# A change to a kernel

A Trainium2 kernel in raw Bass. Each change is traced through the code before it is run; then its result is given, and at the end why.

## The inputs

From the reference program:

~~~python
kernel_name = 'mk_xattn_ffn_d1_seqx_r8_81d914'
~~~

The reference program's inputs, by name, type and shape:

~~~text
x: float32 [8, 56, 128]
ctx_1024: float32 [8, 1500, 128]
mask_BxS_ik0: int32 [8, 56]
L0_xattn_Wq: float32 [128, 1024]
L0_xattn_Wkv: float32 [128, 2048]
L0_xattn_Wout: float32 [1024, 128]
L0_xattn_bout: float32 [128]
L0_ffn_w1: float32 [8, 128, 512]
L0_ffn_b1: float32 [8, 512]
L0_ffn_w2: float32 [8, 512, 128]
L0_ffn_b2: float32 [8, 128]
~~~

## The kernel

This version passes the check below. Parts that the changes do not touch are left out, as marked.

~~~python
from contextlib import ExitStack
import concourse.bass as bass
from concourse import mybir
F32 = mybir.dt.float32
F32R = mybir.dt.float32r
I32 = mybir.dt.int32
ALU = mybir.AluOpType
ACT = mybir.ActivationFunctionType
AX = mybir.AxisListType
HEADS = 16
DIM_HEAD = 64
SCALE = DIM_HEAD ** -0.5
MASK_NEG = 1000000.0
LN_EPS = 1e-5
GELU_CUBIC = 0.044715
GELU_SLOPE = 2.0 * (2.0 / 3.141592653589793) ** 0.5
P = 128
class Batch:
    def __init__(self, i, off):
        self.i, self.off, self.parity = i, off, off % 2
    def at(self, c, k):
        if self.i is None:
            return c * self.off + k
        return self.i * (2 * c) + (c * self.off + k)
    def later(self, n):
        return Batch(self.i, self.off + n)
    def pick(self, t):
        return t[:, self.off, :] if self.i is None else t[:, bass.ds(self.at(1, 0), 1), :].rearrange("p a q -> p (a q)")
class Tally:
    def __init__(self, per_round, rounds):
        self.per_round, self.rounds, self.n, self.i, self.start = per_round, rounds, 0, None, 0
    def enter(self, i):
        self.i, self.start = i, self.n
    def leave(self):
        assert self.n - self.start == self.per_round, (self.n - self.start, self.per_round)
        self.i, self.n = None, self.start + self.per_round * self.rounds
    def value(self, n=None):
        n = self.n if n is None else n
        return n if self.i is None else self.i * self.per_round + n
    def add(self):
        self.n += 1
        return self.value()
def wait(eng, sem, value):
    if not isinstance(value, int) or value > 0:
        eng.wait_ge(sem, value)
def xattn_ffn(nc, x_pairs, ctx, ctx_t, mask_q, wq_t, wk_t, wv_t, w_out, b_out, w1, b1_t, w2, b2, out):
    B, N, D = out.shape
    M = ctx.shape[1]
    E, _, FF = w1.shape
    TM = 12
    MT = M // TM
    Q = HEADS * N
    QT = Q // P
    CH = Q // 2
    KM = 3
    MC = M // KM
    PAIRS = B // 2
    ROUNDS = PAIRS - 1
    FT = FF // P
    HP = HEADS // 2
    TOK = 64
    RING = 3
    assert D == P and MT * TM == M and QT * P == Q and MC * KM == M and E == B and TM % RING == 0
    REFINE_AT, ATT_N_AT, CTX_HI_AT, Z_AT = (4, 1), (4, 2), (3, 2), (7, 1)
    CTXT_HI_AT = [(0, 1), (1, 1), (2, 1)]
    MAX_AT = [
        [(1, 1), (1, 2), (2, 0), (2, 1), (2, 2), (4, 0), (4, 1), (4, 2), (5, 0), (5, 2), (6, 0), (6, 1), (6, 2), (7, 0), (7, 2), (8, 1), (9, 0), (9, 1), (9, 2), (10, 0), (10, 1)],
        [(1, 1), (1, 2), (2, 0), (2, 1), (2, 2), (4, 0), (4, 1), (4, 2), (5, 0), (5, 2), (6, 0), (6, 1), (6, 2), (7, 0), (7, 2), (8, 1), (9, 0), (9, 1), (9, 2), (10, 0), (10, 1)],
    ]
    SUM_AT, Y_AT, ZT_AT, HID_AT, OUT_AT = (3, 0), (5, 1), (8, 0), (8, 2), (11, 2)
    SUM_DRAINED = (3, 2)
    XNT_MAXIMA = 5
    LATE_QUERIES = 3
    FOLD_AT = [(3, 0), (3, 1), (3, 2), (4, 0)]
    SHIFT_AT = (0, 1)
    SEEDED = TM - 2
    assert all(len(m) == QT * KM and SHIFT_AT < m[0] for m in MAX_AT)
    FIRST_JOBS = 2 + 2 * QT * KM + 2 + 4
    ROUND_JOBS = 2 * (QT * KM + 2 + 2) + 4
    with ExitStack() as stack:
        def sb(name, shape, dt=F32):
            return stack.enter_context(nc.sbuf_tensor(name, shape, dt))
        def sem(name):
            return stack.enter_context(nc.semaphore(name))
        ctx_raw = sb("ctx_raw", [P, TM, D])
        ctxt_raw = sb("ctxt_raw", [P, M])
        ctx_hi = sb("ctx_hi", [P, 2, TM, D], F32R)
        ctx_lo = sb("ctx_lo", [P, 2, TM, D], F32R)
        ctxt_hi = sb("ctxt_hi", [P, 2, M], F32R)
        ctxt_lo = sb("ctxt_lo", [P, 2, M], F32R)
        qk = sb("qk", [P, B, Q])
        qk_hi = sb("qk_hi", [P, 2, Q], F32R)
        qk_lo = sb("qk_lo", [P, 2, Q], F32R)
        ex = sb("ex", [P, RING, Q])
# ... lines 95 to 98 left out
        shift_row = sb("shift_row", [P, Q])
        chunk_max = sb("chunk_max", [P, KM, QT])
        row_max = sb("row_max", [P, 3, QT])
        att = sb("att", [P, Q])
# ... lines 103 to 135 left out
        ident8 = sb("ident8", [P, P])
        ones = sb("ones", [P, P])
        ones_r = sb("ones_r", [P, P], F32R)
        ps_s = stack.enter_context(nc.psum_tensor("ps_s", [P, 2, 2, 512], F32))
        ps_a = stack.enter_context(nc.psum_tensor("ps_a", [P, 2, 512], F32))
        ps_x = stack.enter_context(nc.psum_tensor("ps_x", [P, 2, 512], F32))
# ... lines 142 to 149 left out
        ctx_hi_ready, ctx_lo_ready = sem("ctx_hi_ready"), sem("ctx_lo_ready")
        qk_hi_ready, qk_lo_ready = sem("qk_hi_ready"), sem("qk_lo_ready")
        shift_ready, seeded = sem("shift_ready"), sem("seeded")
        scores_ready, ex_ready, ex_hi_ready, ex_lo_ready = sem("scores_ready"), sem("ex_ready"), sem("ex_hi_ready"), sem("ex_lo_ready")
        ex_summed, pv_done, att_ready = sem("ex_summed"), sem("pv_done"), sem("att_ready")
        job_ready, job_free = sem("job_ready"), sem("job_free")
# ... lines 156 to 158 left out
        gelu_capped, sigmoid_ready = sem("gelu_capped"), sem("sigmoid_ready")
        vec_step, act_step = sem("vec_step"), sem("act_step")
        block = stack.enter_context(nc.Block())
        def half(t):
            return t.rearrange("p (c q) -> p c q", c=2)
        def folded_heads(w, n):
            return w[:, :, :].rearrange("p (j r) d -> p r j d", r=2)[:, n % 2, 4 * (n // 2):4 * (n // 2) + 4, :]
        def tokens_of(first, end):
            return xn_t[:, first:end, :].rearrange("p i (e n) -> p (i e) n", e=2)[:, :, 0:N]
        def later_bank(h):
            return ps_a[:, h % 2, 0:(B - 2) * N].rearrange("p (b n) -> p b n", n=N)
        def new_jobs():
            return Tally(ROUND_JOBS, ROUNDS)
        @block.sync
        def _(sp):
            sp.dma_start(x_tok[:, :, :], x_pairs).then_inc(x_in, 16)
            for half_in, j in zip(wqk_in, (0, HP // 2)):
                for w, w_t in enumerate((wq_t, wk_t)):
                    sp.dma_start(wqk_raw[:, w, j:j + HP // 2], w_t[:, j:j + HP // 2]).then_inc(half_in, 16)
            def load_batch(b):
                n = b.at(1, 0)
                wait(sp, ctxt_lo_ready, b.at(KM, 0))
                sp.dma_start(ctxt_raw[:, :], ctx_t[bass.ds(n, 1), :, :].rearrange("a d m -> d (a m)")).then_inc(ctxt_in, 16)
                wait(sp, ctx_lo_ready, b.at(KM, 0))
                sp.dma_start(ctx_raw[0:MT, :, :], ctx[bass.ds(n, 1), :, :].rearrange("a (t p) d -> p (a t) d", t=TM)).then_inc(ctx_in, 16)
            def load_experts(i):
                sp.dma_start(w1_sb[:, :, :], w1[bass.ds(i * 2, 2), :, :].rearrange("e d f -> d e f")).then_inc(ffn_in, 16)
                for e in range(2):
                    sp.dma_start(w2_sb[:, e, :, :], w2[bass.ds(i * 2 + e, 1), :, :].rearrange("a (t p) d -> p (a t) d", p=P)).then_inc(ffn_in, 16)
            def store_batch(i, e):
                sp.dma_start(out[bass.ds(i * 2 + e, 1), :, :].rearrange("a n d -> (a n) d"),
                             out_sb[TOK * e:TOK * e + N, :]).then_inc(out_stored, 16)
            def store_pair(i, drained):
                sp.wait_ge(job_free, drained)
                for e in range(2):
                    store_batch(i, e)
                sp.wait_ge(out_stored, i * 32 + 32)
            load_batch(Batch(None, 0))
            sp.dma_start(mask_sb[:, :], mask_q).then_inc(small_in, 16)
            sp.dma_start(b1_sb[:, :], b1_t).then_inc(small_in, 16)
            sp.dma_start(b2_sb[:, :, :], b2).then_inc(small_in, 16)
            sp.dma_start(bout_sb[:, :], b_out).then_inc(small_in, 16)
            sp.dma_start(wvo_raw[:, 0], wv_t).then_inc(wvo_in, 16)
            sp.dma_start(wvo_raw[:, 1], w_out).then_inc(wvo_in, 16)
            load_experts(0)
            load_batch(Batch(None, 1))
            load_batch(Batch(None, 2))
            with sp.Fori(0, ROUNDS - 1) as i:
                load_batch(Batch(i, 3))
                load_batch(Batch(i, 4))
                store_pair(i, i * ROUND_JOBS + FIRST_JOBS + ROUND_JOBS)
                load_experts(i + 1)
            load_batch(Batch(None, B - 1))
            store_pair(ROUNDS - 1, FIRST_JOBS + ROUNDS * ROUND_JOBS)
            load_experts(ROUNDS)
            for e, drained in enumerate((2 + 2 + 4, 2 + 2 + 4 + 2 + 4)):
                sp.wait_ge(job_free, FIRST_JOBS + ROUNDS * ROUND_JOBS + drained)
                store_batch(ROUNDS, e)
            sp.wait_ge(out_stored, 32 * PAIRS)
        @block.tensor
        def _(pe):
            jobs = new_jobs()
            def job():
                wait(pe, job_free, jobs.value(jobs.n - 1))
                bank = jobs.n % 2
                jobs.add()
                return ps_x[:, bank, :]
            def fold(bank, raw, n):
                j0, r = 4 * (n // 2), n % 2
                for j in range(j0, j0 + 4):
                    mm = nc.tensor.matmul(bank[:, (j - j0) * P:(j - j0 + 1) * P],
                                          raw[64 * r:64 * r + 64, 0, j, :], raw[64 * r:64 * r + 64, 1, j, :],
                                          start=True, stop=True)
                return mm
            def fold_qk(n):
                wait(pe, fold_drained, n - 1)
                pe.wait_ge(wqk_in[n // 2], 32)
                fold(ps_a[:, n % 2, :], wqk_raw, n).then_inc(fold_filled, 1)
            def fold_vo_job(n):
                bank = job()
                if n == 0:
                    pe.wait_ge(wvo_in, 32)
                fold(bank, wvo_raw, n).then_inc(job_ready, 1)
            def queries(bank, j):
                for k in range(4):
                    mm = nc.tensor.matmul(bank[:, k * 2 * N:(k + 1) * 2 * N].rearrange("p (b n) -> p b n", n=N),
                                          w_qk[:, 4 * j + k, :], tokens_of(0, 1), start=True, stop=True)
                mm.then_inc(qk_filled, 1)
            def later_queries(h):
                wait(pe, later_drained, h - 1)
                nc.tensor.matmul(later_bank(h), w_qk[:, h, :], tokens_of(1, PAIRS), start=True, stop=True).then_inc(later_filled, 1)
            def scores(b, t, between):
                u = b.parity
                seed = t >= 2
                if seed:
                    pe.wait_ge(seeded, b.at(SEEDED, t - 1))
                else:
                    wait(pe, ex_hi_ready, b.at(TM, t - 1))
                if t == 0:
                    if b.i is None and b.off == 0:
                        pe.wait_ge(qk_drained, HEADS // 4)
                    pe.wait_ge(ctxt_lo_ready, b.at(KM, KM))
                    pe.wait_ge(qk_lo_ready, b.at(2, 2))
                rows = slice(t * MT, (t + 1) * MT)
                chunks = [slice(c * CH, (c + 1) * CH) for c in range(2)]
                dst = [ps_s[0:MT, t % 2, c, 0:CH] for c in range(2)]
                for n, (a, q) in enumerate([(ctxt_hi, qk_hi), (ctxt_hi, qk_lo), (ctxt_lo, qk_hi)]):
                    if n == 2:
                        between()
                    for c in range(2):
                        mm = nc.tensor.matmul(dst[c], a[:, u, rows], q[:, u, chunks[c]], start=(n == 0 and not seed),
                                              stop=(n == 2 and seed), skip_group_check=seed)
                if not seed:
                    pe.wait_ge(shift_ready, b.at(1, 1))
                    for c in range(2):
                        mm = shift_rows(dst[c], MT, c, start=False)
                mm.then_inc(scores_ready, 1)
            def shift_rows(dst, rows, c, start):
                diag = shift_diag[:, :, :].rearrange("p t q -> p (t q)")
                return nc.tensor.matmul(dst, ones_r[:, 0:rows], diag[:, c * CH:(c + 1) * CH], start=start, stop=True)
            def probs_ctx(b, t, between=None):
                u = b.parity
                pe.wait_ge(ex_lo_ready, b.at(TM, t + 1))
                if t == 0:
                    pe.wait_ge(ctx_lo_ready, b.at(KM, KM))
                    wait(pe, att_ready, b.at(1, 0))
                    if b.i is None and b.off == 0:
                        pe.wait_ge(later_drained, HEADS)
                terms = [(ctx_hi, ex_hi), (ctx_hi, ex_lo), (ctx_lo, ex_hi)]
                for n, (a, e) in enumerate(terms):
                    if n == 2 and between is not None:
                        between()
                    for c in range(2):
                        mm = nc.tensor.matmul(ps_a[:, c, 0:CH], a[0:MT, u, t, :], e[0:MT, t % RING, c * CH:(c + 1) * CH],
                                              start=(t == 0 and n == 0), stop=(t == TM - 1 and n == 2))
                mm.then_inc(pv_done, 1)
            def max_job(b, k, t):
                bank = job()
                u = b.parity
                nc.tensor.matmul(bank[:, 0:MC], qk_hi[:, u, t * P:(t + 1) * P], ctxt_hi[:, u, k * MC:(k + 1) * MC],
                                 start=True, stop=True).then_inc(job_ready, 1)
            def sum_jobs(b):
                pe.wait_ge(ex_summed, b.at(TM - 1, TM - 1))
                for c in range(2):
                    nc.tensor.matmul(job()[:, 0:CH], ones[0:MT, :], ex_sum[0:MT, b.parity, c * CH:(c + 1) * CH],
                                     start=True, stop=True).then_inc(job_ready, 1)
            def y_job(pair):
                bank = job()
                for h in range(HEADS):
                    if h == 0 or h == HP and pair.half == 1:
                        pe.wait_ge(att_n_ready, (pair.at_pair(1, 2) if pair.half is None else B - 1 + pair.half + h // HP) + 1)
                    mm = nc.tensor.matmul(bank[pair.tokens(), 0:D], att_n[:, h, pair.tokens()], w_vo[:, h, :],
                                          start=(h == 0), stop=(h == HEADS - 1))
                mm.then_inc(job_ready, 1)
            zt_drained = [None]
            def zt_job(pair):
                bank = job()
                pe.wait_ge(z_ready, pair.at_pair(1))
                tokens = pair.tokens()
                nc.tensor.transpose(bank[:, tokens], z[tokens, :], ident[tokens, tokens]).then_inc(job_ready, 1)
                zt_drained[0] = jobs.value()
            def hidden_job(pair):
                bank = job()
                pe.wait_ge(job_free, zt_drained[0])
                pe.wait_ge(ffn_in, pair.at_pair(1, 48))
                for e in pair.experts():
                    for f in range(FT):
                        g = e * FT + f
                        mm = nc.tensor.matmul(bank[:, g * TOK:(g + 1) * TOK], w1_sb[:, e, f * P:(f + 1) * P],
                                              z_t[:, e * TOK:(e + 1) * TOK], start=True, stop=True)
                mm.then_inc(job_ready, 1)
            def out_job(pair):
                bank = job()
                pe.wait_ge(gelu_ready, pair.at_pair(1))
                for e in pair.experts():
                    for f in range(FT):
                        mm = nc.tensor.matmul(bank[e * TOK:(e + 1) * TOK, 0:D], hid[:, e * FT + f, :], w2_sb[:, e, f, :],
                                              start=(f == 0), stop=(f == FT - 1))
                mm.then_inc(job_ready, 1)
            def iteration(b, prepare=True, pair=None):
                def jobs_at(at):
                    if at == SHIFT_AT:
                        for c in range(2):
                            shift_rows(job()[:, 0:CH], P, c, start=True).then_inc(job_ready, 1)
                    if b.off == 0 and at in FOLD_AT:
                        fold_vo_job(FOLD_AT.index(at))
                    if b.off > 0 and at == SUM_AT:
                        sum_jobs(b.later(-1))
                    if prepare and at in MAX_AT[b.parity]:
                        k, t = divmod(MAX_AT[b.parity].index(at), QT)
                        if t == 0:
                            pe.wait_ge(ctxt_hi_ready, b.later(1).at(KM, k + 1))
                        if (k, t) == (0, 0):
                            pe.wait_ge(qk_hi_ready, b.later(1).at(1, 0))
                        max_job(b.later(1), k, t)
                    if pair is not None:
                        for place, do in ((Y_AT, y_job), (ZT_AT, zt_job), (HID_AT, hidden_job), (OUT_AT, out_job)):
                            if at == place:
                                do(pair)
                for t in range(TM):
                    scores(b, t, lambda: jobs_at((t, 0)))
                    jobs_at((t, 1))
                    if t >= 2:
                        probs_ctx(b, t - 2, lambda: jobs_at((t, 2)))
                    elif b.off > 0:
                        probs_ctx(b.later(-1), TM - 2 + t, lambda: jobs_at((t, 2)))
                    else:
                        jobs_at((t, 2))
            def xnt_job(first, end, step):
                bank = job()
                pe.wait_ge(xn_ready, step)
                for i in range(first, end):
                    mm = nc.tensor.transpose(bank[:, (i - first) * P:(i - first + 1) * P], xn_tok[:, i, :], ident[:, :])
                mm.then_inc(job_ready, 1)
            first = Batch(None, 0)
            fold_qk(0)
            fold_qk(1)
            pe.wait_ge(ident_ready, 1)
            xnt_job(0, 1, 1)
            pe.wait_ge(job_free, jobs.value())
            maxima = 0
            def next_max():
                nonlocal maxima
                t, k = divmod(maxima, KM)
                pe.wait_ge(qk_drained, -(-(t + 1) * P // (4 * N)))
                pe.wait_ge(ctxt_hi_ready, k + 1)
                max_job(first, k, t)
                maxima += 1
            def first_queries(j):
                if j % 2 == 0:
                    pe.wait_ge(fold_drained, j + 2)
                queries(ps_s[:, j // 2, j % 2, :], j)
            first_queries(0)
            first_queries(1)
            for _ in range(XNT_MAXIMA - 2):
                next_max()
            for n in (2, 3):
# ... lines 396 to 400 left out
            first_queries(2)
            pe.wait_ge(job_free, xnt_jobs)
            for h in range(HEADS):
                if h == LATE_QUERIES:
                    first_queries(3)
                if maxima < QT * KM:
                    next_max()
                later_queries(h)
            assert maxima == QT * KM
            iteration(Batch(None, 0))
            with pe.Fori(0, ROUNDS) as i:
                jobs.enter(i)
                iteration(Batch(i, 1))
                iteration(Batch(i, 2), pair=Pair(i))
            jobs.leave()
            last = Batch(None, B - 1)
            iteration(last, prepare=False, pair=Pair(None, ROUNDS, half=0))
            for t in range(TM - 2, TM):
                probs_ctx(last, t)
            sum_jobs(last)
            pair = Pair(None, ROUNDS, half=1)
            y_job(pair)
            zt_job(pair)
            hidden_job(pair)
            out_job(pair)
        @block.scalar
        def _(act):
            jobs = new_jobs()
            steps = Tally(2 * 2 + 1 + 1, ROUNDS)
            def exponentials(b, t):
                slot = t % RING
                src = ps_s[0:MT, t % 2, :, 0:CH]
                act.wait_ge(scores_ready, b.at(TM, t + 1))
                wait(act, ex_lo_ready, b.at(TM, t - RING + 1))
                wait(act, ex_summed, b.at(TM - 1, max(t - RING, 1)) if t >= RING else b.at(TM - 1, t - RING + 1))
                nc.scalar.activation(half(ex[0:MT, slot, :]), src, ACT.Exp, scale=SCALE).then_inc(ex_ready, 1)
                wait(act, pv_done, b.at(TM, t - RING + 1))
                nc.scalar.activation(half(ex_hi[0:MT, slot, :]), src, ACT.Exp, scale=SCALE).then_inc(ex_hi_ready, 1)
            def seed(b, t):
                act.wait_ge(ex_hi_ready, b.at(TM, t - 1))
                if t == 2:
                    act.wait_ge(job_free, jobs.value())
                nc.scalar.copy(ps_s[0:MT, t % 2, :, 0:CH], half(shift_row[0:MT, :])).then_inc(seeded, 1)
            def ctx_hi_chunk(b, k):
                act.wait_ge(ctx_in, b.at(16, 16))
                tiles = slice(k * TM // KM, (k + 1) * TM // KM)
                nc.scalar.copy(ctx_hi[0:MT, b.parity, tiles, :], ctx_raw[0:MT, tiles, :]).then_inc(ctx_hi_ready, 1)
            def qk_hi_part(b):
                nc.scalar.copy(qk_hi[:, b.parity, :], b.pick(qk)).then_inc(qk_hi_ready, 1)
            def att_out(b):
                act.wait_ge(pv_done, b.at(TM, TM))
                act.wait_ge(att_n_ready, b.at(1, 1))
                nc.scalar.copy(half(att[:, :]), ps_a[:, :, 0:CH]).then_inc(att_ready, 1)
            def inverse_sums(b):
                act.wait_ge(att_n_ready, b.at(1, 1))
                logs = []
                def logarithm(c):
                    n = jobs.n
                    jobs.add()
                    act.wait_ge(job_ready, jobs.value(n + 1))
                    nc.scalar.activation(log_sum[:, c * CH:(c + 1) * CH], ps_x[:, n % 2, 0:CH], ACT.Ln).then_inc(act_step, 1)
                    logs.append(steps.add())
                def inverse(c):
                    cols = slice(c * CH, (c + 1) * CH)
                    act.wait_ge(act_step, logs[c])
                    nc.scalar.activation(inv_sum[:, cols], log_sum[:, cols], ACT.Exp, scale=-1.0).then_inc(inv_ready, 1)
                logarithm(0)
                if b.off == B - 1:
                    inverse(0)
                    logarithm(1)
# ... lines 471 to 474 left out
            def inverse_std(rows, first, end, value):
                act.wait_ge(var_ready, value)
                nc.scalar.activation(logv[rows, first:end], veps[rows, first:end], ACT.Ln).then_inc(act_step, 1)
                act.wait_ge(act_step, steps.add())
                nc.scalar.activation(rstd0[rows, first:end], logv[rows, first:end], ACT.Exp, scale=-0.5).then_inc(rstd_ready, 1)
            def gelu_exp(pair):
                act.wait_ge(gelu_in_ready, pair.at_pair(1))
                g = pair.tokens(2 * FT)
                nc.scalar.activation(hid_e[:, g, :], hid_u[:, g, :], ACT.Exp, scale=-GELU_SLOPE).then_inc(gelu_exp_ready, 1)
            def gelu_sigmoid(pair):
                act.wait_ge(gelu_capped, pair.at_pair(1))
                g = pair.tokens(2 * FT)
                nc.scalar.activation(hid_e[:, g, :], hid_u[:, g, :], ACT.Ln, bias=1.0).then_inc(act_step, 1)
                act.wait_ge(act_step, steps.add())
                nc.scalar.activation(hid_u[:, g, :], hid_e[:, g, :], ACT.Exp, scale=-1.0).then_inc(sigmoid_ready, 1)
            def iteration(b, prepare=True, pair=None):
                for t in range(TM):
                    if t == 0:
                        jobs.n += 2
                    if t == SUM_AT[0] and b.off > 0:
                        jobs.n += sum(at < SUM_AT for at in MAX_AT[b.parity]) if prepare else 0
                        inverse_sums(b.later(-1))
                        jobs.n += sum(at > SUM_AT for at in MAX_AT[b.parity]) if prepare else 0
                        jobs.n += 4 if pair is not None else 0
                    if pair is not None:
                        if t == Y_AT[0] + 1:
                            inverse_std(pair.tokens(), 0, 1, pair.at_pair(3))
                        if t == HID_AT[0] + 2:
                            gelu_exp(pair)
                        if t == HID_AT[0] + 3:
                            gelu_sigmoid(pair)
                    exponentials(b, t)
                    if prepare and t == 0:
                        qk_hi_part(b.later(1))
                    if t == 1 and b.off > 0:
                        att_out(b.later(-1))
                    if t + 2 < TM:
                        seed(b, t + 2)
            def drain_fold(n):
                act.wait_ge(fold_filled, n + 1)
                nc.scalar.copy(folded_heads(w_qk, n), ps_a[:, n % 2, :].rearrange("p (j d) -> p j d", d=P)).then_inc(fold_drained, 1)
            def drain_queries(j):
                act.wait_ge(qk_filled, j + 1)
                src = ps_s[:, j // 2, j % 2, 0:8 * N].rearrange("p (k e n) -> p k e n", k=4, e=2)
                cols = slice(j * 4 * N, (j + 1) * 4 * N)
                nc.scalar.copy(qk_hi[:, 0, cols].rearrange("p (k n) -> p k n", n=N), src[:, :, 0, :])
                nc.scalar.copy(qk[:, 0:2, cols].rearrange("p e (k n) -> p k e n", n=N), src).then_inc(qk_drained, 1)
            def drain_later_queries(h):
                act.wait_ge(later_filled, h + 1)
                nc.scalar.copy(qk[:, 2:B, h * N:(h + 1) * N], later_bank(h)).then_inc(later_drained, 1)
            nc.scalar.preload_act_table_set("natural_log_exp_and_others")
            inverse_std(slice(0, P), 0, 1, 1)
            drain_fold(0)
            drain_fold(1)
            inverse_std(slice(0, P), 1, PAIRS, 2)
# ... lines 530 to 532 left out
            drain_fold(3)
            for k in range(KM):
                ctx_hi_chunk(Batch(None, 0), k)
            drain_queries(2)
            for h in range(HEADS):
                if h == LATE_QUERIES:
                    drain_queries(3)
                drain_later_queries(h)
            jobs.n = 2 + QT * KM
            iteration(Batch(None, 0))
            jobs.n = FIRST_JOBS
# ... lines 544 to 550 left out
            last = Batch(None, B - 1)
            iteration(last, prepare=False, pair=Pair(None, ROUNDS, half=0))
            att_out(last)
            inverse_sums(last)
# ... lines 555 to 559 left out
        def _(dve):
# ... lines 561 to 563 left out
            def step(ins):
                ins.then_inc(vec_step, 1)
                dve.wait_ge(vec_step, steps.add())
            def filled():
                n = jobs.n
                dve.wait_ge(job_ready, jobs.value(n + 1))
                jobs.add()
                return ps_x[:, n % 2, :]
            def lo_part(b, t):
                slot = t % RING
                dve.wait_ge(ex_hi_ready, b.at(TM, t + 1))
                wait(dve, pv_done, b.at(TM, t - RING + 1))
                nc.vector.tensor_tensor(ex_lo[0:MT, slot, :], ex[0:MT, slot, :], ex_hi[0:MT, slot, :].bitcast(F32),
                                        ALU.subtract).then_inc(ex_lo_ready, 1)
            def max_part(k, t):
                nc.vector.tensor_reduce(chunk_max[:, k, t:t + 1], filled()[:, 0:MC], AX.X, ALU.max).then_inc(job_free, 1)
            def shifts(b):
                dve.wait_ge(job_free, jobs.value())
                step(nc.vector.tensor_reduce(row_max[:, 0, :], chunk_max[:, :, :].rearrange("p k t -> p t k"), AX.X, ALU.max))
                pen = negpen[:, b.off * QT:(b.off + 1) * QT] if b.i is None else negpen[:, bass.ds(b.at(QT, 0), QT)]
                step(nc.vector.scalar_tensor_tensor(out=row_max[:, 1, :], in0=row_max[:, 0, :], scalar=SCALE, in1=pen,
                                                    op0=ALU.mult, op1=ALU.add))
                step(nc.vector.scalar_tensor_tensor(out=row_max[:, 2, :], in0=row_max[:, 1, :], scalar=-1.0, in1=pen,
                                                    op0=ALU.mult, op1=ALU.add))
                nc.vector.tensor_tensor(shift_diag[:, :, :],
                                        ident8[:, :].unsqueeze(1).to_broadcast([P, QT, P]),
                                        row_max[:, 2, :].unsqueeze(2).to_broadcast([P, QT, P]), ALU.mult).then_inc(shift_ready, 1)
            def ctxt_hi_chunk(b, k):
                dve.wait_ge(ctxt_in, b.at(16, 16))
                nc.vector.tensor_copy(ctxt_hi[:, b.parity, k * MC:(k + 1) * MC], ctxt_raw[:, k * MC:(k + 1) * MC]).then_inc(ctxt_hi_ready, 1)
            def ctx_hi_chunk(b, k):
                dve.wait_ge(ctx_in, b.at(16, 16))
                tiles = slice(k * TM // KM, (k + 1) * TM // KM)
                nc.vector.tensor_copy(ctx_hi[0:MT, b.parity, tiles, :], ctx_raw[0:MT, tiles, :]).then_inc(ctx_hi_ready, 1)
            def drain_sum(b, c):
                bank = filled()
                cols = slice(c * CH, (c + 1) * CH)
                dve.wait_ge(inv_ready, b.at(2, c + 1))
                nc.vector.tensor_tensor(log_sum[:, cols], bank[:, 0:CH], inv_sum[:, cols], ALU.mult).then_inc(job_free, 1)
                drained[0] = jobs.value()
            def refine_inverse(first=0, end=HEADS):
                cols = slice(first * N, end * N)
                dve.wait_ge(job_free, drained[0])
                step(nc.vector.scalar_tensor_tensor(out=inv_sum[:, cols], in0=log_sum[:, cols], scalar=2.0, in1=inv_sum[:, cols],
                                                    op0=ALU.subtract, op1=ALU.mult, reverse0=True))
            def normalise_att(b, first=0, end=HEADS):
                cols = slice(first * N, end * N)
                dve.wait_ge(att_ready, b.at(1, 1))
                nc.vector.tensor_tensor(att_n[:, first:end, TOK * b.parity:TOK * b.parity + N],
                                        att[:, cols].rearrange("p (h n) -> p h n", n=N),
                                        inv_sum[:, cols].rearrange("p (h n) -> p h n", n=N), ALU.mult).then_inc(att_n_ready, 1)
            def refine_rstd(rows, first, end, value):
                c = slice(first, end)
                dve.wait_ge(rstd_ready, value)
                step(nc.vector.tensor_tensor(corr[rows, c], veps[rows, c], rstd0[rows, c], ALU.mult))
                step(nc.vector.tensor_tensor(rstd[rows, c], corr[rows, c], rstd0[rows, c], ALU.mult))
                step(nc.vector.tensor_scalar(corr[rows, c], rstd[rows, c], -0.5, 1.5, ALU.mult, ALU.add))
                step(nc.vector.tensor_tensor(rstd[rows, c], corr[rows, c], rstd0[rows, c], ALU.mult))
            def residual(pair):
                r = pair.tokens()
                bank = filled()
                nc.vector.tensor_tensor(x1[r, :], bank[r, 0:D], pair.pick(x_tok)[r], ALU.add).then_inc(job_free, 1)
                dve.wait_ge(job_free, jobs.value())
                step(nc.vector.bn_stats(stats[r, 0, :], x1[r, :]))
                nc.vector.tensor_tensor(x2[r, :], x1[r, :], pair.pick(b2_sb)[r], ALU.add)
                step(nc.vector.bn_aggr(meanvar[r, 0, :], stats[r, 0, :]))
                nc.vector.tensor_scalar(veps[r, 0:1], meanvar[r, 0, 1:2], LN_EPS, None, ALU.add).then_inc(var_ready, 1)
            def normalise(pair):
                r = pair.tokens()
                refine_rstd(r, 0, 1, pair.at_pair(3))
                nc.vector.tensor_scalar(z[r, :], x1[r, :], meanvar[r, 0, 0:1], rstd[r, 0:1], ALU.subtract, ALU.mult).then_inc(z_ready, 1)
            def z_transposed(pair):
                r = pair.tokens()
                nc.vector.tensor_copy(z_t[:, r], filled()[:, r]).then_inc(job_free, 1)
            def hidden(pair):
                bank = filled().rearrange("p (g n) -> p g n", n=TOK)
                n = 2 * FT
                g = pair.tokens(n)
                b1 = b1_sb[:, pair.off * n:(pair.off + 1) * n] if pair.i is None else b1_sb[:, bass.ds(pair.i * n, n)]
                nc.vector.tensor_tensor(hid[:, g, :], bank[:, g, :], b1.unsqueeze(2).to_broadcast([P, n, TOK])[:, g, :],
                                        ALU.add).then_inc(job_free, 1)
                dve.wait_ge(job_free, jobs.value())
                step(nc.vector.scalar_tensor_tensor(out=hid_e[:, g, :], in0=hid[:, g, :], scalar=GELU_CUBIC, in1=hid[:, g, :],
                                                    op0=ALU.mult, op1=ALU.mult))
                nc.vector.scalar_tensor_tensor(out=hid_u[:, g, :], in0=hid_e[:, g, :], scalar=1.0, in1=hid[:, g, :],
                                               op0=ALU.add, op1=ALU.mult).then_inc(gelu_in_ready, 1)
            def gelu_cap(pair):
                dve.wait_ge(gelu_exp_ready, pair.at_pair(1))
                g = pair.tokens(2 * FT)
                nc.vector.tensor_scalar(hid_u[:, g, :], hid_e[:, g, :], 2.0 ** 63, None, ALU.min).then_inc(gelu_capped, 1)
            def gelu(pair):
                dve.wait_ge(sigmoid_ready, pair.at_pair(1))
                g = pair.tokens(2 * FT)
                nc.vector.tensor_tensor(hid[:, g, :], hid[:, g, :], hid_u[:, g, :], ALU.mult).then_inc(gelu_ready, 1)
            def output(pair):
                r = pair.tokens()
                nc.vector.tensor_tensor(out_sb[r, :], filled()[r, 0:D], x2[r, :], ALU.add).then_inc(job_free, 1)
            def folded(n):
                nc.vector.tensor_copy(folded_heads(w_vo, n), filled().rearrange("p (j d) -> p j d", d=P)).then_inc(job_free, 1)
            def xn_transposed(first, end):
                nc.vector.tensor_copy(xn_t[:, first:end, :].rearrange("p i n -> p (i n)"),
                                      filled()[:, 0:(end - first) * P]).then_inc(job_free, 1)
            def iteration(b, prepare=True, pair=None):
                def drain(at):
                    if at == SHIFT_AT:
                        wait(dve, seeded, b.at(SEEDED, 0))
                        for c in range(2):
                            nc.vector.tensor_copy(shift_row[:, c * CH:(c + 1) * CH], filled()[:, 0:CH]).then_inc(job_free, 1)
                    if b.off == 0 and at in FOLD_AT:
                        folded(FOLD_AT.index(at))
                    if b.off > 0 and at == SUM_DRAINED:
                        for c in range(2):
                            drain_sum(b.later(-1), c)
                    if prepare and at in MAX_AT[b.parity]:
                        max_part(*divmod(MAX_AT[b.parity].index(at), QT))
                    if pair is not None:
                        if at == Y_AT:
                            residual(pair)
                        if at == ZT_AT:
                            z_transposed(pair)
                        if at == HID_AT:
                            hidden(pair)
                        if at == OUT_AT:
                            output(pair)
                def between(at):
                    if prepare and at in CTXT_HI_AT:
                        ctxt_hi_chunk(b.later(1), CTXT_HI_AT.index(at))
                    if b.off > 0 and at == REFINE_AT:
                        refine_inverse()
                    if b.off > 0 and at == ATT_N_AT:
                        normalise_att(b.later(-1))
                    if prepare and at == CTX_HI_AT:
                        for k in range(KM):
                            ctx_hi_chunk(b.later(1), k)
                    if pair is not None and at == Z_AT:
                        normalise(pair)
                    if pair is not None and at == (HID_AT[0] + 2, 1):
                        gelu_cap(pair)
                    if pair is not None and at == (HID_AT[0] + 3, 1):
                        gelu(pair)
                    if prepare and at == (TM - 1, 1):
                        shifts(b.later(1))
                for t in range(TM):
                    drain((t, 0))
                    between((t, 0))
                    if t > 0:
                        lo_part(b, t - 1)
                    elif b.off > 0:
                        lo_part(b.later(-1), TM - 1)
                    between((t, 1))
                    drain((t, 1))
# ... lines 715 to 717 left out
            def statistics(first, end):
                for i in range(first, end):
                    nc.vector.bn_stats(stats[:, i, :], x_tok[:, i, :]).then_inc(vec_step, 1)
                    steps.add()
                dve.wait_ge(vec_step, steps.value())
                for i in range(first, end):
                    nc.vector.bn_aggr(meanvar[:, i, :], stats[:, i, :]).then_inc(vec_step, 1)
                    steps.add()
                dve.wait_ge(vec_step, steps.value())
                nc.vector.tensor_scalar(veps[:, first:end], meanvar[:, first:end, 1], LN_EPS, None, ALU.add).then_inc(var_ready, 1)
            def norm_x(first, end, value):
                refine_rstd(slice(0, P), first, end, value)
                for i in range(first, end):
                    ins = nc.vector.tensor_scalar(xn_tok[:, i, :], x_tok[:, i, :], meanvar[:, i, 0:1], rstd[:, i:i + 1],
                                                  ALU.subtract, ALU.mult)
                ins.then_inc(xn_ready, 1)
            step(nc.vector.memset(ones[:, :], 1.0))
            nc.vector.tensor_copy(ones_r[:, :], ones[:, :])
            dve.wait_ge(ident_ready, 1)
            nc.vector.tensor_scalar(ident8[:, :], ident[:, :], 1.0 / SCALE, None, ALU.mult)
            dve.wait_ge(x_in, 16)
            statistics(0, 1)
            statistics(1, PAIRS)
            norm_x(0, 1, 1)
            xn_transposed(0, 1)
            norm_x(1, PAIRS, 2)
            for k in range(KM):
                ctxt_hi_chunk(Batch(None, 0), k)
            dve.wait_ge(small_in, 64)
            nc.vector.tensor_scalar(negpen[:, :], mask_sb[:, :], MASK_NEG, -MASK_NEG, ALU.mult, ALU.add)
            for i in range(PAIRS):
                ins = nc.vector.tensor_tensor(x_tok[:, i, :], x_tok[:, i, :], bout_sb[:, :], ALU.add)
            step(ins)
            for t in range(QT):
                for k in range(KM):
                    if t * KM + k == XNT_MAXIMA:
                        xn_transposed(1, PAIRS)
                    max_part(k, t)
            shifts(Batch(None, 0))
            iteration(Batch(None, 0))
            dve.wait_ge(att_n_ready, 1)
            with dve.Fori(0, ROUNDS) as i:
                jobs.enter(i)
                steps.enter(i)
# ... lines 762 to 765 left out
            last = Batch(None, B - 1)
            iteration(last, prepare=False, pair=Pair(None, ROUNDS, half=0))
            lo_part(last, TM - 1)
            for c in range(2):
# ... lines 770 to 781 left out
        def _(pool):
            def add_tile(b, t):
                pool.wait_ge(ex_ready, b.at(TM, t + 1))
                dst = ex_sum[0:MT, b.parity, :]
                left = ex[0:MT, 0, :] if t == 1 else dst
                if t > 1:
                    pool.wait_ge(ex_summed, b.at(TM - 1, t - 1))
                nc.gpsimd.tensor_tensor(dst, left, ex[0:MT, t % RING, :], ALU.add).then_inc(ex_summed, 1)
            def qk_lo_chunk(b, c):
                if b.i is None and b.off == 0:
                    pool.wait_ge(qk_drained, 2 * (c + 1))
                else:
                    pool.wait_ge(qk_hi_ready, b.at(1, 0))
                cols = slice(c * CH, (c + 1) * CH)
                nc.gpsimd.tensor_tensor(qk_lo[:, b.parity, cols], b.pick(qk)[:, cols], qk_hi[:, b.parity, cols].bitcast(F32),
                                        ALU.subtract).then_inc(qk_lo_ready, 1)
            def ctxt_lo_chunk(b, k):
                pool.wait_ge(ctxt_hi_ready, b.at(KM, k + 1))
                cols = slice(k * MC, (k + 1) * MC)
                nc.gpsimd.tensor_tensor(ctxt_lo[:, b.parity, cols], ctxt_raw[:, cols], ctxt_hi[:, b.parity, cols].bitcast(F32),
                                        ALU.subtract).then_inc(ctxt_lo_ready, 1)
            def ctx_lo_chunk(b, k):
                pool.wait_ge(ctx_hi_ready, b.at(KM, k + 1))
                tiles = slice(k * TM // KM, (k + 1) * TM // KM)
                nc.gpsimd.tensor_tensor(ctx_lo[0:MT, b.parity, tiles, :], ctx_raw[0:MT, tiles, :],
                                        ctx_hi[0:MT, b.parity, tiles, :].bitcast(F32), ALU.subtract).then_inc(ctx_lo_ready, 1)
            def iteration(b, prepare=True):
                for t in range(TM):
                    if t > 0:
                        add_tile(b, t)
                    if b.off == 0 and t == FOLD_AT[-1][0] + 2:
                        pool.wait_ge(job_free, FIRST_JOBS - sum(at > FOLD_AT[-1] for at in MAX_AT[0]))
                        nc.gpsimd.memset(att_n[:, :, :], 0.0).then_inc(att_n_ready, 1)
                    if prepare and t in (1, 2):
                        qk_lo_chunk(b.later(1), t - 1)
                    if prepare and 3 <= t < 3 + KM:
                        ctxt_lo_chunk(b.later(1), t - 3)
                    if prepare and 7 <= t < 7 + KM:
                        ctx_lo_chunk(b.later(1), t - 7)
            nc.gpsimd.memset(ident[:, :], 0.0).then_inc(const_step, 1)
            pool.wait_ge(const_step, 1)
            nc.gpsimd.affine_select(out=ident[:, :], in_=ident[:, :], compare_op=ALU.not_equal, fill=1.0, base=0,
                                    pattern=[[-1, P]], channel_multiplier=1).then_inc(ident_ready, 1)
            for k in range(KM):
                ctxt_lo_chunk(Batch(None, 0), k)
            for c in range(2):
                qk_lo_chunk(Batch(None, 0), c)
            for k in range(KM):
                ctx_lo_chunk(Batch(None, 0), k)
            iteration(Batch(None, 0))
            with pool.Fori(0, ROUNDS) as i:
                iteration(Batch(i, 1))
                iteration(Batch(i, 2))
            iteration(Batch(None, B - 1), prepare=False)
class Pair:
    def __init__(self, i, off=0, half=None):
        self.i, self.off, self.half = i, off, half
    def at_pair(self, k, c=1):
        later = 1 if self.half == 1 and c == 1 else 0
        return c * (self.off + k) + later if self.i is None else self.i * c + c * (self.off + k)
    def pick(self, t):
        return t[:, self.off, :] if self.i is None else t[:, bass.ds(self.i + self.off, 1), :].rearrange("p a d -> p (a d)")
    def tokens(self, width=P):
        return slice(0, width) if self.half is None else slice(self.half * width // 2, (self.half + 1) * width // 2)
    def experts(self):
        return (0, 1) if self.half is None else (self.half,)
def kernel(x, ctx_1024, mask_BxS_ik0, L0_xattn_Wq, L0_xattn_Wkv, L0_xattn_Wout, L0_xattn_bout,
# ... lines 849 to 855 left out
    B, N, D = x.shape
# ... lines 857 to 859 left out
    mask_q = np.tile(mask, (1, HEADS)).reshape(B, -1, P).transpose(2, 0, 1).reshape(P, -1)
# ... lines 861 to 874 left out
    args = [nc.dram_tensor(k, a.shape, mybir.dt.from_np(a.dtype), kind="ExternalInput").ap() for k, a in arrays.items()]
    out = nc.dram_tensor("out_y", (B, N, D), F32, kind="ExternalOutput").ap()
# ... lines 877 to 880 left out
~~~

## The check

Each version is built for the chip and then run in the instruction-level simulator with its race detector on. The run must end, and the outputs must be finite and agree with the reference within bounds. A version can fail by a data race, a semaphore race, a deadlock, NaN or inf, wrong values, a read of memory that it has not written, or a refusal by the build. The simulator fills memory that was never written with NaN and refuses most reads of bytes that still belong to an earlier tile.

## Change 1, to the kernel above

~~~diff
--- before.py
+++ after.py
@@ -61,13 +61,15 @@
     TOK = 64
     RING = 3
     assert D == P and MT * TM == M and QT * P == Q and MC * KM == M and E == B and TM % RING == 0
-    REFINE_AT, ATT_N_AT, CTX_HI_AT, Z_AT = (4, 1), (4, 2), (3, 2), (7, 1)
-    CTXT_HI_AT = [(0, 1), (1, 1), (2, 1)]
+    CTXT_LO_AT, QK_LO_AT, CTX_LO_AT = [3, 4, 5], [1, 2], [7, 8, 9]
+    QK_HI_AT = (0, 0)
+    REFINE_AT, ATT_N_AT, CTX_HI_AT, Z_AT = (4, 1), (4, 2), (3, 2), (7, 0)
+    CTXT_HI_AT = [(0, 1), (1, 2), (2, 1)]
     MAX_AT = [
-        [(1, 1), (1, 2), (2, 0), (2, 1), (2, 2), (4, 0), (4, 1), (4, 2), (5, 0), (5, 2), (6, 0), (6, 1), (6, 2), (7, 0), (7, 2), (8, 1), (9, 0), (9, 1), (9, 2), (10, 0), (10, 1)],
-        [(1, 1), (1, 2), (2, 0), (2, 1), (2, 2), (4, 0), (4, 1), (4, 2), (5, 0), (5, 2), (6, 0), (6, 1), (6, 2), (7, 0), (7, 2), (8, 1), (9, 0), (9, 1), (9, 2), (10, 0), (10, 1)],
+        [(1, 1), (1, 2), (2, 0), (2, 1), (2, 2), (4, 0), (4, 1), (4, 2), (5, 0), (5, 2), (6, 0), (6, 1), (6, 2), (7, 0), (7, 2), (8, 1), (9, 0), (9, 1), (9, 2), (10, 1), (10, 2)],
+        [(1, 1), (1, 2), (2, 0), (2, 1), (2, 2), (4, 0), (4, 1), (4, 2), (5, 0), (5, 2), (6, 0), (6, 1), (6, 2), (7, 0), (7, 2), (8, 1), (9, 0), (9, 1), (9, 2), (10, 1), (10, 2)],
     ]
-    SUM_AT, Y_AT, ZT_AT, HID_AT, OUT_AT = (3, 0), (5, 1), (8, 0), (8, 2), (11, 2)
+    SUM_AT, Y_AT, ZT_AT, HID_AT, OUT_AT = (3, 0), (5, 0), (8, 0), (8, 2), (10, 0)
     SUM_DRAINED = (3, 2)
     XNT_MAXIMA = 5
     LATE_QUERIES = 3
@@ -370,7 +372,12 @@
                 for i in range(first, end):
                     mm = nc.tensor.transpose(bank[:, (i - first) * P:(i - first + 1) * P], xn_tok[:, i, :], ident[:, :])
                 mm.then_inc(job_ready, 1)
+            def keep_clock(n):
+                for _ in range(n):
+                    nc.tensor.matmul(ps_s[:, 1, 1, 0:P], ones[:, :], ones[:, :], start=True, stop=True)
             first = Batch(None, 0)
+            pe.wait_ge(vec_step, 1)
+            keep_clock(9)
             fold_qk(0)
             fold_qk(1)
             pe.wait_ge(ident_ready, 1)
@@ -419,9 +426,12 @@
                 probs_ctx(last, t)
             sum_jobs(last)
             pair = Pair(None, ROUNDS, half=1)
+            keep_clock(10)
             y_job(pair)
+            keep_clock(10)
             zt_job(pair)
             hidden_job(pair)
+            keep_clock(8)
             out_job(pair)
         @block.scalar
         def _(act):
@@ -445,8 +455,6 @@
                 act.wait_ge(ctx_in, b.at(16, 16))
                 tiles = slice(k * TM // KM, (k + 1) * TM // KM)
                 nc.scalar.copy(ctx_hi[0:MT, b.parity, tiles, :], ctx_raw[0:MT, tiles, :]).then_inc(ctx_hi_ready, 1)
-            def qk_hi_part(b):
-                nc.scalar.copy(qk_hi[:, b.parity, :], b.pick(qk)).then_inc(qk_hi_ready, 1)
             def att_out(b):
                 act.wait_ge(pv_done, b.at(TM, TM))
                 act.wait_ge(att_n_ready, b.at(1, 1))
@@ -504,8 +512,6 @@
                         if t == HID_AT[0] + 3:
                             gelu_sigmoid(pair)
                     exponentials(b, t)
-                    if prepare and t == 0:
-                        qk_hi_part(b.later(1))
                     if t == 1 and b.off > 0:
                         att_out(b.later(-1))
                     if t + 2 < TM:
@@ -595,6 +601,8 @@
                 dve.wait_ge(ctx_in, b.at(16, 16))
                 tiles = slice(k * TM // KM, (k + 1) * TM // KM)
                 nc.vector.tensor_copy(ctx_hi[0:MT, b.parity, tiles, :], ctx_raw[0:MT, tiles, :]).then_inc(ctx_hi_ready, 1)
+            def qk_hi_part(b):
+                nc.vector.tensor_copy(qk_hi[:, b.parity, :], b.pick(qk)).then_inc(qk_hi_ready, 1)
             def drain_sum(b, c):
                 bank = filled()
                 cols = slice(c * CH, (c + 1) * CH)
@@ -686,6 +694,8 @@
                         if at == OUT_AT:
                             output(pair)
                 def between(at):
+                    if prepare and at == QK_HI_AT:
+                        qk_hi_part(b.later(1))
                     if prepare and at in CTXT_HI_AT:
                         ctxt_hi_chunk(b.later(1), CTXT_HI_AT.index(at))
                     if b.off > 0 and at == REFINE_AT:
@@ -812,12 +822,12 @@
                     if b.off == 0 and t == FOLD_AT[-1][0] + 2:
                         pool.wait_ge(job_free, FIRST_JOBS - sum(at > FOLD_AT[-1] for at in MAX_AT[0]))
                         nc.gpsimd.memset(att_n[:, :, :], 0.0).then_inc(att_n_ready, 1)
-                    if prepare and t in (1, 2):
-                        qk_lo_chunk(b.later(1), t - 1)
-                    if prepare and 3 <= t < 3 + KM:
-                        ctxt_lo_chunk(b.later(1), t - 3)
-                    if prepare and 7 <= t < 7 + KM:
-                        ctx_lo_chunk(b.later(1), t - 7)
+                    if prepare and t in QK_LO_AT:
+                        qk_lo_chunk(b.later(1), QK_LO_AT.index(t))
+                    if prepare and t in CTXT_LO_AT:
+                        ctxt_lo_chunk(b.later(1), CTXT_LO_AT.index(t))
+                    if prepare and t in CTX_LO_AT:
+                        ctx_lo_chunk(b.later(1), CTX_LO_AT.index(t))
             nc.gpsimd.memset(ident[:, :], 0.0).then_inc(const_step, 1)
             pool.wait_ge(const_step, 1)
             nc.gpsimd.affine_select(out=ident[:, :], in_=ident[:, :], compare_op=ALU.not_equal, fill=1.0, base=0,
~~~

### Trace

1. The diff, in order.
 - Constants: the GpSimd positions get names with the same values (`[3, 4, 5]`, `[1, 2]`, `[7, 8, 9]`). `QK_HI_AT = (0, 0)` is new. `Z_AT` goes (7,1) to (7,0). `CTXT_HI_AT[1]` goes (1,1) to (1,2). The last two `MAX_AT` entries go (10,0),(10,1) to (10,1),(10,2). `Y_AT` goes (5,1) to (5,0), and `OUT_AT` (11,2) to (10,0). These touch `ps_x` jobs, `job_ready`, `job_free`.
 - TensorE: `keep_clock` writes `ps_s[:, 1, 1, 0:P]` from `ones`. It is called 9 times at the start behind `vec_step >= 1`, and 10, 10 and 8 times in the tail.
 - `qk_hi_part` leaves ScalarE (after `exponentials(b, 0)`) for VectorE `between((0, 0))`; it touches `qk_hi` and `qk_hi_ready`.
 - GpSimd: conditions are rewritten with `.index(t)`.

2. Sizes. `MAX_AT` has 21 entries = QT*KM with KM = 3, so QT = 7, Q = 896, CH = 448 and N = 56. The new lists still have 21 sorted entries. The GpSimd rewrite gives the same chunk numbers: t=1,2 give 0,1; t=3..5 give 0..2; t=7..9 give 0..2. Nothing moves there.

3. First `keep_clock`. Who writes `ones`? `step(nc.vector.memset(ones[:, :], 1.0))` is the first printed VectorE step, and `vec_step` reaches 1 on its completion. The target is one 2 KiB bank, 128 fp32 columns wide, with fp32 operands. The later writer of that bank is `first_queries(3)`, also on TensorE with `start=True`, and matmuls complete in program order. The Trainium skill's PSUM page says a first matmul clears the bits over its bank and overwrites, so no sum keeps the filler.

4. Tail `keep_clock`. Could ScalarE still be reading `ps_s` slot 1 for tile 11? `probs_ctx(last, 11)` waits for `ex_lo_ready` 12 of that batch. That follows `lo_part`, which waits `ex_hi_ready` 12, the increment on the second Exp reading the bank. Both reads are over before the filler.

5. `CTXT_HI_AT` (1,2). Chunk 1 is first needed by TensorE at maximum index 7, position (4,1). GpSimd consumes it at t = 4. Neither is needed to let VectorE reach (1,2), so no cycle forms. The `(t, 2)` calls on VectorE lie in the left-out lines 715 to 717; other positions such as `ATT_N_AT = (4, 2)` depend on them.

6. `Y_AT` (5,0) now shares a position with maximum index 8. TensorE issues `max_job` then `y_job`; VectorE runs `max_part` then `residual`. The order and bank parity match. `y_job` needs `att_n_ready` from `normalise_att` at (4,2), which VectorE reaches before `drain((5, 0))`. `normalise_att` needs `att_ready`, sent by ScalarE at t = 1. That dependency goes forward.

7. `Z_AT` (7,0). `refine_rstd` needs `rstd_ready`. ScalarE sends it in `inverse_std` when `t == Y_AT[0] + 1`, which is 6, before `exponentials(b, 6)`. Its `var_ready` comes from `residual` at (5,0). The transposed `z` is used at (8,0), so this also resolves.

8. `qk_hi_part` source. Is `qk[:, 1]` written when VectorE first reads it? The last first-batch maxima follow `pe.wait_ge(qk_drained, 4)` (7*128/224 = 4), and VectorE consumed their `job_ready`. The source is ordered. TensorE's wait for `qk_hi_ready` at (1,1) follows VectorE's (0,0).

9. `qk_hi_part` destination. In batch 1 it writes parity 0, which `scores(first, 11)` reads in its n=0 and n=2 products. Has VectorE observed that tile? Before (0,0) of batch 1 it has done `lo_part(first, 10)`, which waits `ex_hi_ready` 11, and the maximum at (10,2); both may precede tile 11's scores. `shifts` waits only on VectorE's own work, and `att_n_ready >= 1` is the GpSimd memset. The wait for `ex_hi_ready` 12 is in `lo_part(b.later(-1), TM - 1)`, printed after `between((0, 0))`. The old ScalarE copy followed `scores_ready` of the next batch's tile 0. No printed line orders this write after the read. Lines 715 to 717 and 762 to 765 are left out. In usual timing tile 11's scores, seeded at ScalarE t = 9, would finish well before `shifts` ends, so any overlap is a matter of ordering rather than of values.

10. `OUT_AT` (10,0). TensorE meets it inside `scores(b, 10)`, just before n == 2. `out_job` runs `pe.wait_ge(gelu_ready, pair.at_pair(1))`; for i = 0 that is 1. Who increments `gelu_ready`? Only `gelu(pair)` on VectorE, called when `at == (HID_AT[0] + 3, 1)`. `HID_AT` is still (8,2), so that is (11,1). `gelu_cap` sits at (10,1), and ScalarE runs `gelu_exp` at t = 10 and `gelu_sigmoid` at t = 11.

11. VectorE on the same trip. `drain((10, 0))` reaches `if at == OUT_AT: output(pair)`, whose `filled()` waits for `job_ready` of the output job. TensorE increments that only after the `gelu_ready` wait. VectorE cannot reach (10,1), still less (11,1), before `output` returns. TensorE waits for VectorE and VectorE waits for TensorE.

12. Can anything else raise `gelu_ready` to 1? It starts at 0 and the first pair is `Pair(i)` with i = 0 in `Batch(i, 2)`. ScalarE cannot help: `gelu_sigmoid` needs `gelu_capped` from (10,1), also behind the blocked drain. In the old order (11,2) followed (11,1). The cycle holds in the first round trip on every schedule.

13. Job totals. `ROUND_JOBS` is unchanged. ScalarE's counts around `SUM_AT` stay 5 before and 16 after, plus 4 for the pair. SyncE's `job_free` target is intact, but it is never reached after step 11.

14. Ranking. The `gelu_ready` cycle is certain, from fully printed lines, and stops the third batch at tile 10. The unordered `qk_hi` overwrite comes a batch earlier, but rests partly on left-out lines and on how the detector judges it. The forecast is a hang, with a data race the closest alternative.

Verdict before the run: it deadlocks (chance of passing: 2 in 100).

### Result

The version failed with a data race.

~~~text
RaceCondition: Single-core race (core 0)
WRITE(qk_hi) without proper synchronization with prior op READ(qk_hi) which is PE instruction #250, but this WRITE is only synchronized with PE instructions through #243.
Prior Instruction I-566 :  PE Matmult out=[dt.float32@ps_s_set+1024:[[2048, 125], [1, 448]]] in=[dt.float32r@qk_hi_set:[[1792, 128], [1, 448]], dt.float32r@ctxt_lo_set+1375:[[3000, 128], [1, 125]]] start_tensor_calc=False stop_tensor_calc=True tile_size=(128, 128) tile_position=(0, 0) 
Current Instruction I-2516 : DVE TensorCopy out=[dt.float32r@qk_hi_set:[[1792, 128], [1, 896]]] in=[dt.float32@qk_set:R[DVE_tmp_2525][[7168, 128], [1, 896]]]  update:S[qk_hi_ready]++1
~~~

## Trying a fix

Step 9 found it: I-2516 is VectorE's batch-1 `qk_hi_part`, I-566 (PE #250) a tile-11 read of `qk_hi`; coverage ends at #243. `QK_HI_AT` must follow `lo_part`'s wait for `ex_hi_ready` 12. Steps 10 to 12 found the hidden `OUT_AT` cycle; the output must follow `gelu`.

~~~diff
--- before.py
+++ after.py
@@ -63,5 +63,5 @@
     assert D == P and MT * TM == M and QT * P == Q and MC * KM == M and E == B and TM % RING == 0
     CTXT_LO_AT, QK_LO_AT, CTX_LO_AT = [3, 4, 5], [1, 2], [7, 8, 9]
-    QK_HI_AT = (0, 0)
+    QK_HI_AT = (0, 1)
     REFINE_AT, ATT_N_AT, CTX_HI_AT, Z_AT = (4, 1), (4, 2), (3, 2), (7, 0)
     CTXT_HI_AT = [(0, 1), (1, 2), (2, 1)]
@@ -70,5 +70,5 @@
         [(1, 1), (1, 2), (2, 0), (2, 1), (2, 2), (4, 0), (4, 1), (4, 2), (5, 0), (5, 2), (6, 0), (6, 1), (6, 2), (7, 0), (7, 2), (8, 1), (9, 0), (9, 1), (9, 2), (10, 1), (10, 2)],
     ]
-    SUM_AT, Y_AT, ZT_AT, HID_AT, OUT_AT = (3, 0), (5, 0), (8, 0), (8, 2), (10, 0)
+    SUM_AT, Y_AT, ZT_AT, HID_AT, OUT_AT = (3, 0), (5, 0), (8, 0), (8, 2), (11, 2)
     SUM_DRAINED = (3, 2)
     XNT_MAXIMA = 5
~~~

At (0,1) `lo_part` has already waited for the previous batch's last Exp, which follows tile 11's matmuls, so the overwrite is ordered. TensorE first needs the new `qk_hi` at (1,1), so no cycle forms. At (11,2) the output follows `gelu` at (11,1). Job counts stay equal. The remaining risk lies in the left-out lines and in the moved `Z_AT`, `Y_AT` and tail `keep_clock`, none of which the failed run reached; their printed waits look sufficient. Chance of passing: 90 in 100.

The patched version passed the check.

The run confirms that both lines together pass; it tested neither alone, and the patched version was not run on a chip. The patch cures both faults. It gives up the copy's place before `lo_part` on VectorE and the earlier output. A wait for `scores_ready` 12 before the copy would order it too, and would keep `QK_HI_AT` at (0, 0) without waiting for tile 11's Exps.

## Why change 1 failed

By the Trainium skill's architecture overview, engines run in parallel and are ordered only through semaphores, so an overwrite on VectorE needs a wait that covers TensorE's last read. Before the change ScalarE copied after `exponentials(b, 0)`, whose `scores_ready` wait asked for 13. A second rule decides `OUT_AT`: an in-order engine must not block on work that needs its own later increment. A chip has the same unordered overwrite and could compute tile 11 from new queries.

The trace in hindsight. Step 9 found the exact pair and wrote "No printed line orders this write after the read". It then weakened this with "In usual timing" and an appeal to left-out lines. Timing is no order.

Step 14 is where the forecast went wrong. It saw that the overwrite "comes a batch earlier" yet ranked the hang first. The write is in `Batch(i, 1)` and the `gelu_ready` cycle in `Batch(i, 2)`, so the detector stops before the cycle is reached.

The second fault, in steps 10 to 12, follows from the printed code once VectorE's calls of `iteration` in the round loop, which are among the left-out lines 762 to 765, are taken to match TensorE's. Step 14's "from fully printed lines" overlooks those calls. No run showed it: the race ended the first one, and the patched version had already moved `OUT_AT` back to (11, 2). The counts in steps 2, 8 and 13 hold. Step 1 takes matmuls for calls: `keep_clock` is called four times and issues 9, 10, 10 and 8 matmuls, which changes nothing. Step 5 misplaces maximum index 7: it is at (4, 2), and (4, 1) is index 6. The slip changes nothing, since VectorE's copy at (1, 2) precedes both.

To carry over. When a copy into a double-buffered operand moves to another engine, list the waits its old place inherited and compute which matmul of the buffer's previous user the new engine has waited for. If two faults are proved, rank first the one whose instructions run earlier, and do not discount a missing order by usual timing.
